# A change to a kernel

A Trainium2 kernel in Tile for eight cores. Each change is traced through the code before it is run; then its result is given, and at the end why.

## The inputs

From the reference program:

~~~python
kernel_name = 'mk_decoder_postln_d1_seqx_r2_952c42'
~~~

The reference program's inputs, by name, type and shape, before any split over the cores:

~~~text
x: bfloat16 [16, 512, 512]
ctx_1024: bfloat16 [16, 512, 512]
L0_attn_Wqkv: bfloat16 [1536, 512]
L0_attn_Wout: bfloat16 [512, 512]
L0_attn_Wgate: bfloat16 [512, 512]
L0_attn_bgate: bfloat16 [512]
L0_attn_decay_param: bfloat16 [16]
L0_ffn_w_gate: bfloat16 [1536, 512]
L0_ffn_w_up: bfloat16 [1536, 512]
L0_ffn_w_down: bfloat16 [512, 1536]
~~~

## The kernel

This version passes the check below.

~~~python
import numpy as np
import ml_dtypes
import concourse.bass as bass
import concourse.tile as tile
from concourse import mybir
from concourse.libnrt import (
    TRN2_NUM_CORES_PER_NODE,
    PhysicalAddress,
    get_dma_mask_from_physical,
    logical_to_physical_core_id,
)
BF = mybir.dt.bfloat16
F32 = mybir.dt.float32
I16 = mybir.dt.int16
U16 = mybir.dt.uint16
ALU = mybir.AluOpType
ACT = mybir.ActivationFunctionType
AX = mybir.AxisListType
NODE = TRN2_NUM_CORES_PER_NODE
PIECES = tuple((i, 1) for i in range(8))
GROUPS = [list(range(8))]
QMAX = 32767.0
def input_shard_spec():
    ax = ("core_a", "core_b", "hbm")
    return {
        "x": (ax, None, None),
        "ctx_1024": (ax, None, None),
        "L0_ffn_w_gate": (ax, None),
        "L0_ffn_w_up": (ax, None),
        "L0_ffn_w_down": (None, ax),
    }
def _plan(node):
    phys = [logical_to_physical_core_id(lg, node, trn_type="TRN2") for lg in range(NODE)]
    return {phys[lg]: (lg % 8, phys[lg - lg % 8]) for lg in range(NODE)}
def _consts():
    ident = np.eye(128, dtype=np.float32)
    p = np.arange(128)
    bones = (p[:, None] // 32 == p[None, :] // 32).astype(np.float32)
    lt = np.zeros((128, 4, 128), np.float32)
    for d in range(4):
        e = p[None, :] + 128 * d - p[:, None]
        lt[:, d, :] = np.where(e >= 0, 0.9 ** np.maximum(e, 0), 0.0)
    return np.concatenate([ident, bones, lt.reshape(128, 512)], axis=1)
def kernel(tc, ins, outs):
    nc = tc.nc
    v, s, g, pe, sy = nc.vector, nc.scalar, nc.gpsimd, nc.tensor, nc.sync
    x, ctx = ins["x"], ins["ctx_1024"]
    wqkv, wout, wgate = ins["L0_attn_Wqkv"], ins["L0_attn_Wout"], ins["L0_attn_Wgate"]
    bgate, decp = ins["L0_attn_bgate"], ins["L0_attn_decay_param"]
    fg, fu, fd = ins["L0_ffn_w_gate"], ins["L0_ffn_w_up"], ins["L0_ffn_w_down"]
    out = outs[0]
    cdram = nc.inline_tensor(_consts().astype(ml_dtypes.bfloat16), name="cbf")
    idf = nc.inline_tensor(np.eye(128, dtype=np.float32), name="cf32")
    wd_dram = nc.dram_tensor("wd_bounce", [192, 512], BF)
    gath = nc.dram_tensor("gath", [1024, 4096], BF)
    from contextlib import ExitStack
    es = ExitStack()
    with es:
        cp = es.enter_context(tc.sbuf_pool(name="const", bufs=1))
        ps_ = tc.psum_pool(name="psum", bufs=1)
        ps = ps_.__enter__()
        def mm_ps(name="mm"):
            return ps.tile([128, 512], F32, name=name, tag="mm", bufs=5)
        def tr_ps(shape, dt=BF):
            return ps.tile(shape, dt, name="trp", tag="tr", bufs=2)
        wp_ = tc.sbuf_pool(name="wts", bufs=1, side="right")
        W = wp_.__enter__()
        cb = cp.tile([128, 768], BF, name="cb")
        idn = cp.tile([128, 128], F32, name="idn")
        ones4 = cp.tile([4, 128], F32, name="ones4")
        mhalf = cp.tile([128, 8], F32, name="mhalf")
        x_tok = cp.tile([128, 8, 512], BF, name="x_tok")
        x2 = cp.tile([128, 8, 512], BF, name="x2")
        xq = W.tile([128, 4, 1024], BF, name="xq")
        eg = W.tile([128, 8, 768], BF, name="eg")
        eu = W.tile([128, 8, 768], BF, name="eu")
        ed = cp.tile([128, 6144], BF, name="ed")
        mg = W.tile([128, 768], BF, name="mg")
        mu = W.tile([128, 768], BF, name="mu")
        ap_ = tc.sbuf_pool(name="attn", bufs=1)
        A = ap_.__enter__()
        wq_nat = A.tile([128, 12, 512], BF, name="wq_nat")
        wg_nat = A.tile([128, 4, 512], BF, name="wg_nat")
        wo_nat = A.tile([128, 4, 512], BF, name="wo_nat")
        gu = A.tile([96, 4, 512], BF, name="gu")
        dn = A.tile([128, 4, 192], BF, name="dn")
        bg4 = A.tile([4, 128], BF, name="bg4")
        dc4 = A.tile([4, 4], BF, name="dc4")
        ct = A.tile([128, 8, 512], BF, name="ct")
        xr = x[:, :, :].flatten().rearrange("(t p f) -> p t f", p=128, f=512)
        wqr = wqkv[:, :].rearrange("(m p) f -> p m f", p=128)
        s.dma_start(out=cb[:], in_=cdram[:, :])
        sy.dma_start(out=x_tok[:, 0:4, :], in_=xr[:, 0:4, :])
        s.dma_start(out=dc4[:], in_=decp[:].rearrange("(m p) -> m p", p=4))
        s.dma_start(out=bg4[:], in_=bgate[:].rearrange("(m p) -> m p", p=128))
        sy.dma_start(out=wq_nat[:, 4:8, :], in_=wqr[:, 4:8, :])
        s.dma_start(out=gu[:, 0:2, :], in_=fg[:, :].rearrange("(t p) f -> p t f", p=96))
        s.dma_start(out=gu[:, 2:4, :], in_=fu[:, :].rearrange("(t p) f -> p t f", p=96))
        sy.dma_start(out=wq_nat[:, 8:12, :], in_=wqr[:, 8:12, :])
        sy.dma_start(out=wq_nat[:, 0:4, :], in_=wqr[:, 0:4, :])
        g.dma_start(out=idn[:], in_=idf[:, :])
        sy.dma_start(out=x_tok[:, 4:8, :], in_=xr[:, 4:8, :])
        sy.dma_start(out=dn[:], in_=fd[:, :].rearrange("(t p) f -> p t f", p=128))
        sy.dma_start(out=wg_nat[:], in_=wgate[:, :].rearrange("(m p) f -> p m f", p=128))
        sy.dma_start(out=wo_nat[:], in_=wout[:, :].rearrange("(m p) f -> p m f", p=128))
        g.dma_start(out=ct[:], in_=ctx[:, :, :].flatten().rearrange("(t p f) -> p t f", p=128, f=512))
        ident, bones, lt = cb[:, 0:128], cb[:, 128:256], cb[:, 256:768]
        s.preload_act_table_set("natural_log_exp_and_others")
        g.memset(ones4[:], 1.0)
        g.memset(mhalf[:], -0.5)
        LN6 = 13.815510557964274
        tiny = A.tile([128, 2], F32, name="tiny")
        g.memset(tiny[:, 0:1], 1e-30)
        g.memset(tiny[:, 1:2], LN6)
        onr = A.tile([1, 512], BF, name="onr")
        g.memset(onr[:], 1.0)
        c2t = ct
        for t in range(8):
            g.tensor_tensor(c2t[:, t, :], ct[:, t, :], ct[:, t, :], ALU.mult)
        xT = [A.tile([128, 4, 512], BF, name=f"xT{b}") for b in range(2)]
        wqT = A.tile([128, 12, 4, 128], BF, name="wqT")
        wgT = A.tile([128, 4, 4, 128], BF, name="wgT")
        woT = A.tile([128, 4, 4, 128], BF, name="woT")
        cols = A.tile([128, 8], F32, name="cols")
        dec = A.tile([128, 4], F32, name="dec")
        outT = [A.tile([128, 4, 512], BF, name=f"outT{b}") for b in range(2)]
        vT = [A.tile([128, 4, 512], BF, name=f"vT{b}") for b in range(2)]
        o2 = vT
        def cpy(eng, dst, src):
            if eng is s:
                s.copy(dst, src)
            else:
                v.tensor_copy(dst, src)
        def transpose_group(dst, srcs, eng):
            w = srcs[0].shape[0]
            pt = tr_ps([128, len(srcs) * w])
            for i, a in enumerate(srcs):
                pe.transpose(pt[:, i * w : (i + 1) * w], a, ident[0 : a.shape[0], 0 : a.shape[0]])
            cpy(eng, dst, pt[:])
        def do_xT(b, c2, eng):
            srcs = [x_tok[:, 4 * b + t, (2 * c2 + c) * 128 : (2 * c2 + c + 1) * 128] for c in range(2) for t in range(4)]
            transpose_group(xT[b][:, 2 * c2 : 2 * c2 + 2, :].rearrange("p a b -> p (a b)"), srcs, eng)
        def do_wT(dst, nat, m2, eng):
            srcs = [nat[:, m, c * 128 : (c + 1) * 128] for m in (2 * m2, 2 * m2 + 1) for c in range(4)]
            transpose_group(dst[:, 2 * m2 : 2 * m2 + 2].rearrange("p a b c -> p (a b c)"), srcs, eng)
        def do_wo(c2, eng):
            srcs = [wo_nat[:, o, (2 * c2 + c) * 128 : (2 * c2 + c + 1) * 128] for c in range(2) for o in range(4)]
            transpose_group(woT[:, 2 * c2 : 2 * c2 + 2].rearrange("p a b c -> p (a b c)"), srcs, eng)
        def do_cols():
            dcb = A.tile([4, 128], BF, name="dcb")
            g.tensor_copy(dcb[:].rearrange("p (a b) -> p a b", b=32), dc4[:].unsqueeze(2).to_broadcast([4, 4, 32]))
            pcol = tr_ps([128, 8])
            pe.transpose(pcol[:, 0:4], bg4[:], ident[0:4, 0:4])
            pe.transpose(pcol[:, 4:8], dcb[:], ident[0:4, 0:4])
            v.tensor_copy(cols[:], pcol[:])
            s.activation(dec[:], cols[:, 4:8], ACT.Exp, scale=-1.0)
            v.tensor_scalar(dec[:], dec[:], 1.0, None, ALU.add)
            v.reciprocal(dec[:], dec[:])
            v.tensor_scalar(dec[:], dec[:], 1e-8, None, ALU.max)
        def quant(src, P, n, dst):
            nb = n // 32
            mx = A.tile([P, nb], F32, name=f"mx{P}", bufs=2)
            rc = A.tile([P, nb], F32, name=f"rc{P}", bufs=2)
            wi = A.tile([P, n], I16, name=f"wi{P}", bufs=2)
            b3 = src.rearrange("p (a b) -> p a b", b=32)
            v.tensor_reduce(mx[:], b3, AX.X, ALU.max, apply_absolute_value=True)
            v.tensor_scalar(mx[:], mx[:], 1.0 / 7.0, 1e-12, ALU.mult, ALU.max)
            v.reciprocal(rc[:], mx[:])
            w3 = wi[:].rearrange("p (a b) -> p a b", b=32)
            v.tensor_tensor(w3, b3, rc[:].unsqueeze(2).to_broadcast([P, nb, 32]), ALU.mult)
            v.tensor_tensor(dst.rearrange("p (a b) -> p a b", b=32), w3, mx[:].unsqueeze(2).to_broadcast([P, nb, 32]), ALU.mult)
        guq = A.tile([96, 4, 512], BF, name="guq")
        dnq = A.tile([128, 768], BF, name="dnq")
        wdT = A.tile([96, 2, 512], BF, name="wdT")
        def do_gu(wsel, mine):
            pt = tr_ps([128, 4, 192])
            for c in range(4):
                for t in range(2):
                    pe.transpose(pt[:, c, t * 96 : (t + 1) * 96], guq[:, 2 * wsel + t, c * 128 : (c + 1) * 128], ident[0:96, 0:96])
            v.tensor_copy(
                mine[:].rearrange("p (i c k) -> p c i k", c=4, k=12),
                pt[:].rearrange("p c (i k) -> p c i k", k=12),
            )
        def do_dn():
            pt = tr_ps([96, 2, 512])
            for t in range(2):
                for h in range(4):
                    pe.transpose(pt[:, t, h * 128 : (h + 1) * 128], dnq[:, h * 192 + t * 96 : h * 192 + (t + 1) * 96], ident)
            v.tensor_copy(wdT[:], pt[:])
            sy.dma_start(out=wd_dram[:, :].rearrange("(t p) f -> p t f", p=96), in_=wdT[:])
        def proj(b, m):
            p_ = mm_ps()
            for c in range(4):
                pe.matmul(p_[:], wqT[:, m, c, :], xT[b][:, c, :], start=(c == 0), stop=(c == 3))
            return p_
        def phi(p_, nm):
            e = A.tile([128, 512], BF, name="e", bufs=3)
            r = A.tile([128, 512], BF, name="r", bufs=3)
            o = A.tile([128, 512], BF, name=nm, bufs=3)
            s.activation(e[:], p_[:], ACT.Exp)
            s.activation(r[:], p_[:], ACT.Relu)
            v.tensor_scalar(e[:], e[:], 1.0, None, ALU.min)
            v.tensor_tensor(o[:], e[:], r[:], ALU.add)
            return o
        def att_a(b, j, mid_pe=None):
            kT = phi(proj(b, 4 + j), "kT")
            pv = proj(b, 8 + j)
            s.copy(vT[b][:, j, :], pv[:])
            if mid_pe:
                mid_pe()
            qT = phi(proj(b, j), "qT")
            kv = A.tile([128, 512], BF, name="kv", bufs=2)
            rkv = A.tile([128, 512], BF, name="rkv", bufs=2)
            rks = A.tile([128, 512], BF, name="rks", bufs=2)
            qk = A.tile([128, 512], BF, name="qk", bufs=2)
            qr = A.tile([128, 512], BF, name="qr", bufs=3)
            db = dec[:, j : j + 1].to_broadcast([128, 512])
            v.tensor_tensor_scan(rks[:], db, kT[:], 0.0, ALU.mult, ALU.add)
            v.tensor_tensor(qk[:], qT[:], rks[:], ALU.mult)
            v.tensor_tensor(kv[:], kT[:], vT[b][:, j, :], ALU.mult)
            v.tensor_tensor_scan(rkv[:], db, kv[:], 0.0, ALU.mult, ALU.add)
            v.tensor_tensor(qr[:], qT[:], rkv[:], ALU.mult)
            return qk, qr
        def att_b(b, j, qk, qr):
            pd = ps.tile([128, 512], F32, name="pd", tag="pd", bufs=1)
            pe.matmul(pd[:], bones, qk[:], start=True, stop=True)
            ld = A.tile([128, 512], F32, name="ld", bufs=2)
            rd = A.tile([128, 512], BF, name="rd", bufs=2)
            s.activation(ld[:], pd[:], ACT.Ln, bias=tiny[:, 0:1])
            s.activation(ld[:], ld[:], ACT.Relu, bias=tiny[:, 1:2])
            s.activation(rd[:], ld[:], ACT.Exp, bias=tiny[:, 1:2], scale=-1.0)
            v.tensor_tensor(outT[b][:, j, :], rd[:], qr[:], ALU.mult)
        def gate(b, m):
            pg = mm_ps()
            for c in range(4):
                pe.matmul(pg[:], wgT[:, m, c, :], outT[b][:, c, :], start=(c == 0), stop=(c == 3))
            gt = A.tile([128, 512], BF, name="gt", bufs=3)
            s.activation(gt[:], pg[:], ACT.Sigmoid, bias=cols[:, m : m + 1])
            d = A.tile([128, 512], BF, name="d", bufs=2)
            v.tensor_tensor(d[:], outT[b][:, m, :], vT[b][:, m, :], ALU.subtract)
            v.tensor_tensor(d[:], d[:], gt[:], ALU.mult)
            v.tensor_tensor(o2[b][:, m, :], d[:], vT[b][:, m, :], ALU.add)
        def q_gu(t):
            quant(gu[:, t, :], 96, 512, guq[:, t, :])
        r1 = wq_nat
        def do_r1(T):
            t = T % 4
            pr = mm_ps()
            for d_ in range(t + 1):
                pe.matmul(pr[:], lt[:, d_ * 128 : (d_ + 1) * 128], c2t[:, T - d_, :], start=(d_ == 0), stop=(d_ == t))
            s.activation(r1[:, T, :], pr[:], ACT.Identity, bias=1.0)
        with tc.manual_schedule(engines={mybir.EngineType.Activation, mybir.EngineType.PE}):
            do_xT(0, 0, v)
            do_xT(0, 1, s)
            do_wT(wqT, wq_nat, 2, v)
            do_wT(wqT, wq_nat, 4, s)
            extra = {
                0: lambda: (do_wT(wqT, wq_nat, 3, v), do_wT(wqT, wq_nat, 5, s), do_wT(wqT, wq_nat, 1, v)),
                1: lambda: (do_xT(1, 0, s), do_xT(1, 1, v)),
                2: lambda: (do_wT(wgT, wg_nat, 0, s), do_r1(0), do_r1(1)),
                3: lambda: (do_wT(wgT, wg_nat, 1, s), do_r1(2), do_r1(3)),
                4: lambda: (do_wo(0, s), do_gu(0, mg), do_r1(4)),
                5: lambda: (do_wo(1, s), do_gu(1, mu), do_r1(5)),
                6: lambda: (do_dn(), do_r1(6), do_r1(7)),
            }
            pend = None
            for n in range(8):
                b, j = n // 4, n % 4
                if n == 0:
                    st_ = att_a(b, j, lambda: (do_cols(), do_wT(wqT, wq_nat, 0, v)))
                else:
                    st_ = att_a(b, j)
                if n < 4:
                    q_gu(n)
                if n == 4:
                    quant(dn[:].rearrange("p a b -> p (a b)"), 128, 768, dnq[:])
                if pend is not None:
                    att_b(*pend)
                if n in extra:
                    extra[n]()
                pend = (b, j) + st_
            gate_order = [(b, m) for b in range(2) for m in range(4)]
            att_b(*pend)
            s.preload_act_table_set("sigmoid_and_others")
            for b, m in gate_order:
                gate(b, m)
        with tc.collective(replica_groups=GROUPS, shared_outs=[eg[:], eu[:], ed[:]], sems=3) as cc:
            cc.remote_dma_broadcast_einops(eg[:], mg[:], remote_sem=cc.sems[0], repeat="R p f -> S p R f")
            cc.remote_dma_broadcast_einops(eu[:], mu[:], remote_sem=cc.sems[1], repeat="R p f -> S p R f")
            cc.remote_dma_broadcast_einops(
                ed[:], wd_dram[:, :].rearrange("(i k) f -> i (k f)", k=12), remote_sem=cc.sems[2], repeat="R i f -> S (R i) f"
            )
            cc.wait_inc(cc.sems[0], 16, acquire=[eg[:]])
            cc.wait_inc(cc.sems[1], 16, acquire=[eu[:]])
            cc.wait_inc(cc.sems[2], 16, acquire=[ed[:]])
        xm = cp.tile([128, 512], I16, name="xm")
        am2 = cp.tile([128, 2], F32, name="am2")
        RS = 512.0 ** -0.5
        for T in range(8):
            b, t = T // 4, T % 4
            py = mm_ps()
            for c in range(4):
                pe.matmul(py[:], o2[b][:, c, t * 128 : (t + 1) * 128], woT[:, c].rearrange("p a b -> p (a b)"), start=(c == 0), stop=False)
            pe.matmul(py[:], ident, x_tok[:, T, :], start=False, stop=True)
            def sm(nm, w=1):
                return A.tile([128, w], F32, name=nm, bufs=4)
            hs, hq, nm, nv, ee, rs, nb = [sm(n_) for n_ in ("hs", "hq", "nm", "nv", "ee", "rs", "nb")]
            junk = A.tile([128, 512], BF, name="junk", bufs=2)
            s.activation(junk[:], py[:], ACT.Copy, accum_out=hs[:])
            s.activation(junk[:], py[:], ACT.Square, scale=RS, accum_out=hq[:])
            v.tensor_scalar(nm[:], hs[:], -1.0 / 512.0, None, ALU.mult)
            v.scalar_tensor_tensor(nv[:], nm[:], nm[:], hq[:], ALU.mult, ALU.subtract)
            v.tensor_scalar(ee[:], nv[:], -1e-5, 1e-10, ALU.mult, ALU.add)
            y = A.tile([128, 512], F32, name="y", bufs=3)
            v.scalar_tensor_tensor(y[:], py[:], nm[:], r1[:, T, :], ALU.add, ALU.mult)
            st2, mv2 = sm("st2", 6), sm("mv2", 2)
            v.bn_stats(st2[:], y[:])
            v.bn_aggr(mv2[:], st2[:])
            v.tensor_tensor(ee[:], ee[:], mv2[:, 1:2], ALU.add)
            g.tensor_tensor(rs[:], ee[:], mhalf[:, 0:1], ALU.pow)
            v.scalar_tensor_tensor(nb[:], mv2[:, 0:1], -1.0, rs[:], ALU.mult, ALU.mult)
            s.activation(x2[:, T, :], y[:], ACT.Identity, bias=nb[:], scale=rs[:])
            if T == 7:
                v.tensor_reduce(am2[:, 0:1], xm[:].bitcast(BF), AX.X, ALU.max)
                v.tensor_reduce(am2[:, 1:2], x2[:, T, :], AX.X, ALU.max, apply_absolute_value=True)
            elif T == 0:
                v.tensor_scalar(xm[:], x2[:, T, :].bitcast(I16), 0x7FFF, None, ALU.bitwise_and)
            else:
                xa = A.tile([128, 512], I16, name="xa", bufs=2)
                v.tensor_scalar(xa[:], x2[:, T, :].bitcast(I16), 0x7FFF, None, ALU.bitwise_and)
                v.tensor_tensor(xm[:].bitcast(BF), xm[:].bitcast(BF), xa[:].bitcast(BF), ALU.max)
            if t % 2 == 1:
                pt = tr_ps([128, 4, 256])
                for c in range(4):
                    for t_ in range(2):
                        pe.transpose(pt[:, c, t_ * 128 : (t_ + 1) * 128], x2[:, T - 1 + t_, c * 128 : (c + 1) * 128], ident)
                cpy(v if T == 7 else s, xq[:, :, (T - 1) * 128 : (T + 1) * 128], pt[:])
        ap_.__exit__(None, None, None)
        ps_.__exit__(None, None, None)
        F = es.enter_context(tc.sbuf_pool(name="ffn", bufs=1))
        G = F.tile([128, 8, 12, 128], BF, name="G")
        U = F.tile([128, 8, 12, 128], BF, name="U")
        ps = es.enter_context(tc.psum_pool(name="psum2", bufs=1))
        def gmax(stat, n, nm):
            pt = ps.tile([n, 128], F32, name="gm", tag="sm", bufs=2)
            pe.transpose(pt[:], stat, idn[:])
            lm = cp.tile([n, 1], F32, name=f"lm{nm}")
            v.tensor_reduce(lm[:], pt[:], AX.X, ALU.max)
            al = cp.tile([n, 8], F32, name=f"al{nm}")
            with tc.collective(replica_groups=GROUPS, shared_outs=[al[:]], sems=1) as cc:
                inc = cc.remote_dma_broadcast_einops(al[:], lm[:], remote_sem=cc.sems[0], repeat="R p f -> S p (R f)")
                cc.wait_inc(cc.sems[0], inc, acquire=[al[:]])
            gm = cp.tile([n, 1], F32, name=f"gq{nm}")
            v.tensor_reduce(gm[:], al[:], AX.X, ALU.max)
            dg = cp.tile([n, n], F32, name=f"dg{nm}")
            v.tensor_scalar(dg[:], idn[0:n, 0:n], gm[:], None, ALU.mult)
            pb = ps.tile([128, n], F32, name="gb", tag="sm", bufs=2)
            pe.matmul(pb[:], ones4[0:n, :], dg[:], start=True, stop=True)
            return pb
        def scl(nm):
            return cp.tile([128, 1], F32, name=nm)
        mx2 = gmax(am2[:], 2, "x")
        sx, rx, t0 = scl("sx"), scl("rx"), scl("t0")
        v.tensor_reduce(t0[:], mx2[:], AX.X, ALU.max)
        v.tensor_scalar(sx[:], t0[:], 1.0 / QMAX, 1e-12, ALU.mult, ALU.max)
        v.reciprocal(rx[:], sx[:])
        fp1_ = tc.sbuf_pool(name="ffn1", bufs=1)
        F1 = fp1_.__enter__()
        for b in range(2):
            for c2 in range(2):
                xi = F1.tile([128, 2, 512], I16, name="xi", tag="sp", bufs=2)
                sl = xq[:, 2 * c2 : 2 * c2 + 2, b * 512 : (b + 1) * 512]
                v.tensor_scalar(xi[:], sl, rx[:], None, ALU.mult)
                v.tensor_copy(sl, xi[:])
        def ffn_mm(w, k):
            p_ = ps.tile([128, 8, 128], F32, name="mm2", tag="mm2", bufs=3)
            for b in range(2):
                for c in range(4):
                    lhs = w[:].rearrange("p R f -> p (R f)")[:, c * 12 + k :: 48]
                    pe.matmul(p_[:, 4 * b : 4 * b + 4].rearrange("p a b -> p (a b)"), lhs, xq[:, c, b * 512 : (b + 1) * 512], start=(c == 0), stop=(c == 3))
            return p_
        R = F1.tile([128, 4, 8, 256], BF, name="R")
        s4 = cp.tile([128, 4], F32, name="s4")
        def rmax(dst, src, src2=None):
            v.tensor_tensor(dst, dst if src2 is None else src2, src, ALU.max)
        def fold(h, widths):
            q = R[:, 2 * h : 2 * h + 2].rearrange("p i a b -> p i (a b)")
            for w in widths:
                v.tensor_tensor(q[:, :, 0:w], q[:, :, 0:w], q[:, :, w : 2 * w], ALU.max)
            if widths[-1] == 128:
                v.tensor_reduce(s4[:, 2 * h : 2 * h + 2], q[:, :, 0:128], AX.X, ALU.max)
        def pair(X, kp):
            return X[:, :, 2 * kp : 2 * kp + 2, :].rearrange("p t k f -> p t (k f)")
        def absmask(dst, src):
            v.tensor_scalar(dst.bitcast(I16), src.bitcast(I16), 0x7FFF, None, ALU.bitwise_and)
        Fs = {}
        def gate_part(kp):
            Ga = R[:, 0] if kp == 0 else F1.tile([128, 8, 256], BF, name="Ga", bufs=2)[:]
            Fa = F1.tile([128, 8, 256], BF, name="Fa", bufs=6)[:]
            for i in range(2):
                p_ = ffn_mm(eg, 2 * kp + i)
                s.copy(G[:, :, 2 * kp + i, :], p_[:])
                if kp == 0:
                    h_ = slice(i * 128, (i + 1) * 128)
                    absmask(Ga[:, :, h_], G[:, :, i, :])
                    s.activation(Fa[:, :, h_], G[:, :, i, :], ACT.Silu, scale=sx[:])
                    absmask(Fa[:, :, h_], Fa[:, :, h_])
            if kp:
                s.activation(Fa, pair(G, kp), ACT.Silu, scale=sx[:])
                absmask(Ga, pair(G, kp))
                rmax(R[:, 0], Ga)
                absmask(Fa, Fa)
            if kp == 1:
                rmax(R[:, 1], Fa, Fs[0])
            elif kp:
                rmax(R[:, 1], Fa)
            Fs[kp] = Fa
        def up_part(kp):
            Fa = Fs[kp]
            if kp < 5:
                Ua = R[:, 2] if kp == 0 else F1.tile([128, 8, 256], BF, name="Ua", tag="Ga", bufs=2)[:]
                for i in range(2):
                    p_ = ffn_mm(eu, 2 * kp + i)
                    s.copy(U[:, :, 2 * kp + i, :], p_[:])
                    if kp < 4:
                        s.activation(Ua[:, :, i * 128 : (i + 1) * 128], p_[:], ACT.Abs)
                if kp >= 4:
                    absmask(Ua, pair(U, kp))
                if kp == 0:
                    v.tensor_tensor(R[:, 3], Fa, Ua, ALU.mult)
                else:
                    Pa = F1.tile([128, 8, 256], BF, name="Pa", tag="sp", bufs=2)
                    v.tensor_tensor(Pa[:], Fa, Ua, ALU.mult)
                    rmax(R[:, 2], Ua)
                    rmax(R[:, 3], Pa[:])
                if kp == 4:
                    fold(1, (1024,))
            else:
                for i in range(2):
                    p_ = ffn_mm(eu, 2 * kp + i)
                    s.copy(U[:, :, 2 * kp + i, :], p_[:])
                    Ua = F1.tile([128, 8, 128], BF, name="Ua1", tag="Ga", bufs=2)
                    absmask(Ua[:], U[:, :, 2 * kp + i, :])
                    Pa = F1.tile([128, 8, 128], BF, name="Pa1", tag="sp", bufs=2)
                    v.tensor_tensor(Pa[:], Fa[:, :, i * 128 : (i + 1) * 128], Ua[:], ALU.mult)
                    q = R[:, 2:4].rearrange("p i a b -> p i (a b)")
                    rmax(q[:, 0, 0:1024], Ua[:].rearrange("p a b -> p (a b)"))
                    rmax(q[:, 1, 0:1024], Pa[:].rearrange("p a b -> p (a b)"))
                fold(1, (512, 256, 128))
        def row(nm, n=2):
            return cp.tile([128, n], F32, name=nm)
        for kp in range(6):
            gate_part(kp)
        fold(0, (1024, 512, 256, 128))
        m2 = gmax(s4[:, 0:2], 2, "g")
        ta, sca, rca = row("ta"), row("sca"), row("rca")
        rg, kf = scl("rg"), scl("kf")
        v.tensor_scalar(ta[:], m2[:], 1.0 / QMAX, None, ALU.mult)
        v.tensor_scalar(ta[:, 0:1], ta[:, 0:1], sx[:], None, ALU.mult)
        v.tensor_scalar(sca[:], ta[:], 1e-12, None, ALU.max)
        v.reciprocal(rca[:], sca[:])
        sgc, sfc = sca[:, 0:1], sca[:, 1:2]
        v.tensor_scalar(rg[:], rca[:, 0:1], sx[:], None, ALU.mult)
        v.tensor_scalar(kf[:], rca[:, 1:2], sgc, 1.0 / 65536.0, ALU.mult, ALU.mult)
        def chain_a(T):
            v.tensor_scalar(G[:, T].bitcast(I16), G[:, T], rg[:], None, ALU.mult)
        Bs = {}
        def chain_b(T):
            S_ = F.tile([128, 12, 128], F32, name="S_", bufs=2)
            B_ = F.tile([128, 12, 128], U16, name="B_", bufs=6)
            s.activation(S_[:], G[:, T].bitcast(I16), ACT.Sigmoid, scale=sgc)
            s.activation(B_[:], S_[:], ACT.Copy, scale=65536.0)
            Bs[T] = B_
        def chain_c(T):
            gi = G[:, T].bitcast(I16)
            v.tensor_tensor(G[:, T], gi, Bs[T][:], ALU.mult)
            v.tensor_scalar(gi, G[:, T], kf[:], None, ALU.mult)
        for kp in range(4):
            up_part(kp)
        for T in range(2):
            chain_a(T)
            chain_b(T)
        up_part(4)
        for T in range(2, 5):
            chain_a(T)
            chain_b(T)
        up_part(5)
        for T in range(5, 6):
            chain_a(T)
            chain_b(T)
        mb = gmax(s4[:, 2:4], 2, "u")
        tb, scb, rcb = row("tb"), row("scb"), row("rcb")
        ru, ko = scl("ru"), scl("ko")
        v.tensor_scalar(tb[:], mb[:], sx[:], 1.0 / QMAX, ALU.mult, ALU.mult)
        v.tensor_scalar(scb[:], tb[:], 1e-12, None, ALU.max)
        v.reciprocal(rcb[:], scb[:])
        rso = rcb[:, 1:2]
        v.tensor_scalar(ru[:], rcb[:, 0:1], sx[:], None, ALU.mult)
        v.tensor_scalar(ko[:], rso, sfc, scb[:, 0:1], ALU.mult, ALU.mult)
        dhi = cp.tile([128, 128], BF, name="dhi")
        dlo = cp.tile([128, 128], BF, name="dlo")
        rhi = cp.tile([128, 1], BF, name="rhi")
        rlo = cp.tile([128, 1], F32, name="rlo")
        ep3 = cp.tile([128, 1], F32, name="ep3")
        def diag():
            v.tensor_copy(rhi[:], rso)
            v.tensor_tensor(rlo[:], rso, rhi[:], ALU.subtract)
            v.tensor_scalar(dhi[:], ident, rso, None, ALU.mult)
            v.tensor_scalar(dlo[:], ident, rlo[:], None, ALU.mult)
            v.tensor_scalar(ep3[:], rso, rso, 1e-5, ALU.mult, ALU.mult)
        for T in range(4):
            chain_c(T)
        for T in range(6, 8):
            chain_a(T)
            chain_b(T)
        fp1_.__exit__(None, None, None)
        wp_.__exit__(None, None, None)
        recv_pool = es.enter_context(tc.sbuf_pool(name="recv", bufs=1, side="right"))
        recv = [recv_pool.tile([128, 7, n_, 512], BF, name=f"recv{i}") for i, (_, n_) in enumerate(PIECES)]
        O = x_tok
        gcc = es.enter_context(tc.collective(replica_groups=GROUPS, shared_outs=[r_[:] for r_ in recv], sems=len(PIECES) + 1))
        plans = [_plan(0), _plan(1)]
        of = out[:, :, :].flatten().rearrange("(r t p f) -> r p t f", r=8, p=128, f=512)
        def gather(i):
            t0, n = PIECES[i]
            sem = gcc.sems[i]
            for arm in tc.SwitchCoreId([mybir.EngineType.Pool, mybir.EngineType.SP], n=2 * NODE):
                plan = plans[arm.node_id_4 & 1]
                me = arm.pa.phys
                rank, root = plan[me]
                if rank:
                    pa = PhysicalAddress.from_phys(root)
                    gcc.remote_dma(
                        recv[i][:, rank - 1, :, :].rearrange("p a b -> p (a b)"),
                        O[:, t0 : t0 + n, :].rearrange("p a b -> p (a b)"),
                        remote_sem=sem,
                        pid=pa.pnc,
                        routing_id=pa.rid,
                        dma_engine_mask=get_dma_mask_from_physical(me, root),
                    )
                else:
                    inc = sum(
                        bin(get_dma_mask_from_physical(p_, root)).count("1")
                        for p_, (r_, root_) in plan.items()
                        if root_ == root and r_
                    )
                    sy.dma_start(out=of[0][:, t0 : t0 + n, :], in_=O[:, t0 : t0 + n, :])
                    gcc.wait_inc(sem, inc, acquire=[recv[i][:]])
                    for t in range(t0, t0 + n):
                        sy.dma_start(
                            out=of[1:8][:, :, t, :].rearrange("r p f -> p r f"),
                            in_=recv[i][:, :, t - t0, :],
                        )
        def down(T, ob):
            p_ = ps.tile([128, 512], F32, name="dn", tag="mm2", bufs=3)
            late = T >= 4
            if not late:
                pe.matmul(p_[:], dhi[:], x2[:, T, :], start=True, stop=False)
                pe.matmul(p_[:], dlo[:], x2[:, T, :], start=False, stop=False)
            for k in range(12):
                pe.matmul(p_[:], ob[:, k, :], ed[:, k * 512 : (k + 1) * 512], start=(late and k == 0), stop=(k == 11))
            if late:
                y = F.tile([128, 512], F32, name="y3", bufs=2)
                v.scalar_tensor_tensor(y[:], p_[:], scb[:, 1:2], x2[:, T, :], ALU.mult, ALU.add)
                p_ = y
            st = F.tile([128, 6], F32, name="st3", bufs=4)
            mv = F.tile([128, 2], F32, name="mv3", bufs=4)
            v.bn_stats(st[:], p_[:])
            v.bn_aggr(mv[:], st[:])
            ee = F.tile([128, 1], F32, name="ee3", bufs=4)
            if late:
                v.tensor_scalar(ee[:], mv[:, 1:2], 1e-5, None, ALU.add)
            else:
                v.tensor_tensor(ee[:], mv[:, 1:2], ep3[:], ALU.add)
            rs = F.tile([128, 1], F32, name="rs3", bufs=4)
            g.tensor_tensor(rs[:], ee[:], mhalf[:, 0:1], ALU.pow)
            nb = F.tile([128, 1], F32, name="nb3", bufs=4)
            v.scalar_tensor_tensor(nb[:], mv[:, 0:1], -1.0, rs[:], ALU.mult, ALU.mult)
            s.activation(O[:, T, :], p_[:], ACT.Identity, bias=nb[:], scale=rs[:])
            for i, (t0, n) in enumerate(PIECES):
                if t0 + n - 1 == T:
                    gather(i)
        def tail(T, ui_eng, oi_eng, ob_eng):
            C_ = U[:, T].bitcast(I16)
            if ui_eng is s:
                s.activation(C_, U[:, T], ACT.Copy, scale=ru[:])
            else:
                v.tensor_scalar(C_, U[:, T], ru[:], None, ALU.mult)
            v.tensor_tensor(U[:, T], G[:, T].bitcast(I16), C_, ALU.mult)
            if oi_eng is s:
                s.activation(C_, U[:, T], ACT.Copy, scale=ko[:])
            else:
                v.tensor_scalar(C_, U[:, T], ko[:], None, ALU.mult)
            cpy(ob_eng, U[:, T], C_)
        for T in range(8):
            tail(T, v if T in (0, 6, 7) else s, v, v if T == 7 else s)
            if T == 0:
                diag()
            if T + 4 < 8:
                chain_c(T + 4)
            down(T, U[:, T])
        done = gcc.remote_sem_update_broadcast(gcc.sems[-1]).ins
        gcc.wait_inc(gcc.sems[-1], done.remote_sem_inc(), acquire=[r_[:] for r_ in recv], block_collective=True)
~~~

## The check

Each version is built for the chip and then run in the instruction-level simulator with its race detector on. The run must end, and the outputs must be finite and agree with the reference within bounds. A version can fail by a data race, a semaphore race, a deadlock, NaN or inf, wrong values, a read of memory that it has not written, or a refusal by the build. The simulator fills memory that was never written with NaN and refuses most reads of bytes that still belong to an earlier tile. Tile gives a tile its slot at its first write; tiles of one tag take their slots in the order in which the code first writes them, while other ready work may be reordered; a deadlock over slots is found when the kernel is built.

## Change 1, to the kernel above

~~~diff
--- before.py
+++ after.py
@@ -341,25 +341,41 @@
         G = F.tile([128, 8, 12, 128], BF, name="G")
         U = F.tile([128, 8, 12, 128], BF, name="U")
         ps = es.enter_context(tc.psum_pool(name="psum2", bufs=1))
-        def gmax(stat, n, nm):
+        def gmax(stat, n, nm, f1=None, f2=None, f3=None):
             pt = ps.tile([n, 128], F32, name="gm", tag="sm", bufs=2)
             pe.transpose(pt[:], stat, idn[:])
             lm = cp.tile([n, 1], F32, name=f"lm{nm}")
+            if f1:
+                f1()
             v.tensor_reduce(lm[:], pt[:], AX.X, ALU.max)
             al = cp.tile([n, 8], F32, name=f"al{nm}")
             with tc.collective(replica_groups=GROUPS, shared_outs=[al[:]], sems=1) as cc:
                 inc = cc.remote_dma_broadcast_einops(al[:], lm[:], remote_sem=cc.sems[0], repeat="R p f -> S p (R f)")
                 cc.wait_inc(cc.sems[0], inc, acquire=[al[:]])
+            if f2:
+                f2()
             gm = cp.tile([n, 1], F32, name=f"gq{nm}")
             v.tensor_reduce(gm[:], al[:], AX.X, ALU.max)
             dg = cp.tile([n, n], F32, name=f"dg{nm}")
             v.tensor_scalar(dg[:], idn[0:n, 0:n], gm[:], None, ALU.mult)
             pb = ps.tile([128, n], F32, name="gb", tag="sm", bufs=2)
             pe.matmul(pb[:], ones4[0:n, :], dg[:], start=True, stop=True)
+            if f3:
+                f3()
             return pb
+        wrm = cp.tile([128, 2], F32, name="wrm")
+        def warm_pe(dep, n):
+            wps = ps.tile([128, 512], F32, name="wps", tag="sm", bufs=2)
+            for _ in range(n):
+                pe.matmul(wps[:], ident, dep, start=True, stop=True)
+        def warm_act(func, dep):
+            s.activation(wrm[:, 0:1], dep, func)
         def scl(nm):
             return cp.tile([128, 1], F32, name=nm)
         mx2 = gmax(am2[:], 2, "x")
+        g.memset(wrm[:], 0.0)
+        warm_act(ACT.Silu, am2[:, 0:1])
+        warm_pe(x2[:, 7, :], 24)
         sx, rx, t0 = scl("sx"), scl("rx"), scl("t0")
         v.tensor_reduce(t0[:], mx2[:], AX.X, ALU.max)
         v.tensor_scalar(sx[:], t0[:], 1.0 / QMAX, 1e-12, ALU.mult, ALU.max)
@@ -368,7 +384,7 @@
         F1 = fp1_.__enter__()
         for b in range(2):
             for c2 in range(2):
-                xi = F1.tile([128, 2, 512], I16, name="xi", tag="sp", bufs=2)
+                xi = F1.tile([128, 2, 512], I16, name="xi", tag="UP", bufs=2)
                 sl = xq[:, 2 * c2 : 2 * c2 + 2, b * 512 : (b + 1) * 512]
                 v.tensor_scalar(xi[:], sl, rx[:], None, ALU.mult)
                 v.tensor_copy(sl, xi[:])
@@ -395,7 +411,7 @@
             v.tensor_scalar(dst.bitcast(I16), src.bitcast(I16), 0x7FFF, None, ALU.bitwise_and)
         Fs = {}
         def gate_part(kp):
-            Ga = R[:, 0] if kp == 0 else F1.tile([128, 8, 256], BF, name="Ga", bufs=2)[:]
+            Ga = R[:, 0] if kp == 0 else F1.tile([128, 8, 256], BF, name="Ga", tag="UP", bufs=2)[:]
             Fa = F1.tile([128, 8, 256], BF, name="Fa", bufs=6)[:]
             for i in range(2):
                 p_ = ffn_mm(eg, 2 * kp + i)
@@ -415,53 +431,27 @@
             elif kp:
                 rmax(R[:, 1], Fa)
             Fs[kp] = Fa
-        def up_part(kp):
-            Fa = Fs[kp]
-            if kp < 5:
-                Ua = R[:, 2] if kp == 0 else F1.tile([128, 8, 256], BF, name="Ua", tag="Ga", bufs=2)[:]
-                for i in range(2):
-                    p_ = ffn_mm(eu, 2 * kp + i)
-                    s.copy(U[:, :, 2 * kp + i, :], p_[:])
-                    if kp < 4:
-                        s.activation(Ua[:, :, i * 128 : (i + 1) * 128], p_[:], ACT.Abs)
-                if kp >= 4:
-                    absmask(Ua, pair(U, kp))
-                if kp == 0:
-                    v.tensor_tensor(R[:, 3], Fa, Ua, ALU.mult)
-                else:
-                    Pa = F1.tile([128, 8, 256], BF, name="Pa", tag="sp", bufs=2)
-                    v.tensor_tensor(Pa[:], Fa, Ua, ALU.mult)
-                    rmax(R[:, 2], Ua)
-                    rmax(R[:, 3], Pa[:])
-                if kp == 4:
-                    fold(1, (1024,))
-            else:
-                for i in range(2):
-                    p_ = ffn_mm(eu, 2 * kp + i)
-                    s.copy(U[:, :, 2 * kp + i, :], p_[:])
-                    Ua = F1.tile([128, 8, 128], BF, name="Ua1", tag="Ga", bufs=2)
-                    absmask(Ua[:], U[:, :, 2 * kp + i, :])
-                    Pa = F1.tile([128, 8, 128], BF, name="Pa1", tag="sp", bufs=2)
-                    v.tensor_tensor(Pa[:], Fa[:, :, i * 128 : (i + 1) * 128], Ua[:], ALU.mult)
-                    q = R[:, 2:4].rearrange("p i a b -> p i (a b)")
-                    rmax(q[:, 0, 0:1024], Ua[:].rearrange("p a b -> p (a b)"))
-                    rmax(q[:, 1, 0:1024], Pa[:].rearrange("p a b -> p (a b)"))
-                fold(1, (512, 256, 128))
+        UP = {}
+        def up_mm(kp, act_abs):
+            UP_ = R[:, 2:4] if kp == 0 else F1.tile([128, 2, 8, 256], BF, name="UP", tag="UP", bufs=2)[:]
+            UP[kp] = UP_
+            for i in range(2):
+                p_ = ffn_mm(eu, 2 * kp + i)
+                s.copy(U[:, :, 2 * kp + i, :], p_[:])
+                if act_abs:
+                    s.activation(UP_[:, 0, :, i * 128 : (i + 1) * 128], p_[:], ACT.Abs)
+            if not act_abs:
+                absmask(UP_[:, 0], pair(U, kp))
+        def up_p(kp):
+            v.tensor_tensor(UP[kp][:, 1], Fs[kp], UP[kp][:, 0], ALU.mult)
+        def up_r(kp):
+            if kp:
+                rmax(R[:, 2:4], UP[kp])
         def row(nm, n=2):
             return cp.tile([128, n], F32, name=nm)
-        for kp in range(6):
-            gate_part(kp)
-        fold(0, (1024, 512, 256, 128))
-        m2 = gmax(s4[:, 0:2], 2, "g")
         ta, sca, rca = row("ta"), row("sca"), row("rca")
         rg, kf = scl("rg"), scl("kf")
-        v.tensor_scalar(ta[:], m2[:], 1.0 / QMAX, None, ALU.mult)
-        v.tensor_scalar(ta[:, 0:1], ta[:, 0:1], sx[:], None, ALU.mult)
-        v.tensor_scalar(sca[:], ta[:], 1e-12, None, ALU.max)
-        v.reciprocal(rca[:], sca[:])
         sgc, sfc = sca[:, 0:1], sca[:, 1:2]
-        v.tensor_scalar(rg[:], rca[:, 0:1], sx[:], None, ALU.mult)
-        v.tensor_scalar(kf[:], rca[:, 1:2], sgc, 1.0 / 65536.0, ALU.mult, ALU.mult)
         def chain_a(T):
             v.tensor_scalar(G[:, T].bitcast(I16), G[:, T], rg[:], None, ALU.mult)
         Bs = {}
@@ -475,28 +465,9 @@
             gi = G[:, T].bitcast(I16)
             v.tensor_tensor(G[:, T], gi, Bs[T][:], ALU.mult)
             v.tensor_scalar(gi, G[:, T], kf[:], None, ALU.mult)
-        for kp in range(4):
-            up_part(kp)
-        for T in range(2):
-            chain_a(T)
-            chain_b(T)
-        up_part(4)
-        for T in range(2, 5):
-            chain_a(T)
-            chain_b(T)
-        up_part(5)
-        for T in range(5, 6):
-            chain_a(T)
-            chain_b(T)
-        mb = gmax(s4[:, 2:4], 2, "u")
         tb, scb, rcb = row("tb"), row("scb"), row("rcb")
         ru, ko = scl("ru"), scl("ko")
-        v.tensor_scalar(tb[:], mb[:], sx[:], 1.0 / QMAX, ALU.mult, ALU.mult)
-        v.tensor_scalar(scb[:], tb[:], 1e-12, None, ALU.max)
-        v.reciprocal(rcb[:], scb[:])
         rso = rcb[:, 1:2]
-        v.tensor_scalar(ru[:], rcb[:, 0:1], sx[:], None, ALU.mult)
-        v.tensor_scalar(ko[:], rso, sfc, scb[:, 0:1], ALU.mult, ALU.mult)
         dhi = cp.tile([128, 128], BF, name="dhi")
         dlo = cp.tile([128, 128], BF, name="dlo")
         rhi = cp.tile([128, 1], BF, name="rhi")
@@ -508,11 +479,60 @@
             v.tensor_scalar(dhi[:], ident, rso, None, ALU.mult)
             v.tensor_scalar(dlo[:], ident, rlo[:], None, ALU.mult)
             v.tensor_scalar(ep3[:], rso, rso, 1e-5, ALU.mult, ALU.mult)
-        for T in range(4):
-            chain_c(T)
-        for T in range(6, 8):
-            chain_a(T)
-            chain_b(T)
+        msch = es.enter_context(tc.manual_schedule(engines={mybir.EngineType.Activation, mybir.EngineType.DVE}))
+        for kp in range(6):
+            gate_part(kp)
+        warm_act(ACT.Sigmoid, wrm[:, 1:2])
+        up_mm(0, True)
+        up_p(0)
+        fold(0, (1024, 512, 256, 128))
+        up_mm(1, True)
+        up_mm(2, True)
+        up_mm(3, True)
+        def g1():
+            up_p(1)
+            up_r(1)
+        def g2():
+            up_p(2)
+            up_r(2)
+        m2 = gmax(s4[:, 0:2], 2, "g", g1, g2, lambda: up_p(3))
+        v.tensor_scalar(ta[:], m2[:], 1.0 / QMAX, None, ALU.mult)
+        v.tensor_scalar(ta[:, 0:1], ta[:, 0:1], sx[:], None, ALU.mult)
+        v.tensor_scalar(sca[:], ta[:], 1e-12, None, ALU.max)
+        v.reciprocal(rca[:], sca[:])
+        up_r(3)
+        v.tensor_scalar(rg[:], rca[:, 0:1], sx[:], None, ALU.mult)
+        v.tensor_scalar(kf[:], rca[:, 1:2], sgc, 1.0 / 65536.0, ALU.mult, ALU.mult)
+        up_mm(4, True)
+        chain_a(0)
+        chain_a(1)
+        up_p(4)
+        up_r(4)
+        up_mm(5, False)
+        chain_a(2)
+        up_p(5)
+        up_r(5)
+        chain_b(0)
+        chain_b(1)
+        chain_b(2)
+        fold(1, (1024, 512, 256, 128))
+        def u1():
+            chain_a(3)
+            chain_a(4)
+            chain_c(0)
+            chain_b(3)
+            chain_b(4)
+        def u2():
+            chain_a(5)
+            chain_b(5)
+            chain_c(1)
+        mb = gmax(s4[:, 2:4], 2, "u", u1, u2, lambda: chain_c(2))
+        v.tensor_scalar(tb[:], mb[:], sx[:], 1.0 / QMAX, ALU.mult, ALU.mult)
+        v.tensor_scalar(scb[:], tb[:], 1e-12, None, ALU.max)
+        v.reciprocal(rcb[:], scb[:])
+        v.tensor_scalar(ru[:], rcb[:, 0:1], sx[:], None, ALU.mult)
+        v.tensor_scalar(ko[:], rso, sfc, scb[:, 0:1], ALU.mult, ALU.mult)
+        warm_pe(R[:, 2, 0:2, :].rearrange("p a b -> p (a b)"), 30)
         fp1_.__exit__(None, None, None)
         wp_.__exit__(None, None, None)
         recv_pool = es.enter_context(tc.sbuf_pool(name="recv", bufs=1, side="right"))
@@ -551,15 +571,21 @@
                             out=of[1:8][:, :, t, :].rearrange("r p f -> p r f"),
                             in_=recv[i][:, :, t - t0, :],
                         )
-        def down(T, ob):
+        DN = {}
+        LATE = (0, 4, 5, 6, 7)
+        def down(T):
+            ob = U[:, T]
             p_ = ps.tile([128, 512], F32, name="dn", tag="mm2", bufs=3)
-            late = T >= 4
+            late = T in LATE
             if not late:
                 pe.matmul(p_[:], dhi[:], x2[:, T, :], start=True, stop=False)
                 pe.matmul(p_[:], dlo[:], x2[:, T, :], start=False, stop=False)
             for k in range(12):
                 pe.matmul(p_[:], ob[:, k, :], ed[:, k * 512 : (k + 1) * 512], start=(late and k == 0), stop=(k == 11))
-            if late:
+            DN[T] = p_
+        def ln_a(T):
+            p_ = DN[T]
+            if T in LATE:
                 y = F.tile([128, 512], F32, name="y3", bufs=2)
                 v.scalar_tensor_tensor(y[:], p_[:], scb[:, 1:2], x2[:, T, :], ALU.mult, ALU.add)
                 p_ = y
@@ -568,36 +594,74 @@
             v.bn_stats(st[:], p_[:])
             v.bn_aggr(mv[:], st[:])
             ee = F.tile([128, 1], F32, name="ee3", bufs=4)
-            if late:
+            if T in LATE:
                 v.tensor_scalar(ee[:], mv[:, 1:2], 1e-5, None, ALU.add)
             else:
                 v.tensor_tensor(ee[:], mv[:, 1:2], ep3[:], ALU.add)
             rs = F.tile([128, 1], F32, name="rs3", bufs=4)
             g.tensor_tensor(rs[:], ee[:], mhalf[:, 0:1], ALU.pow)
+            DN[T] = (p_, mv, rs)
+        def ln_b(T):
+            p_, mv, rs = DN[T]
             nb = F.tile([128, 1], F32, name="nb3", bufs=4)
             v.scalar_tensor_tensor(nb[:], mv[:, 0:1], -1.0, rs[:], ALU.mult, ALU.mult)
             s.activation(O[:, T, :], p_[:], ACT.Identity, bias=nb[:], scale=rs[:])
             for i, (t0, n) in enumerate(PIECES):
                 if t0 + n - 1 == T:
                     gather(i)
-        def tail(T, ui_eng, oi_eng, ob_eng):
+        def ui(T, eng):
             C_ = U[:, T].bitcast(I16)
-            if ui_eng is s:
+            if eng is s:
                 s.activation(C_, U[:, T], ACT.Copy, scale=ru[:])
             else:
                 v.tensor_scalar(C_, U[:, T], ru[:], None, ALU.mult)
+        def tail(T, ob_eng):
+            C_ = U[:, T].bitcast(I16)
             v.tensor_tensor(U[:, T], G[:, T].bitcast(I16), C_, ALU.mult)
-            if oi_eng is s:
-                s.activation(C_, U[:, T], ACT.Copy, scale=ko[:])
-            else:
-                v.tensor_scalar(C_, U[:, T], ko[:], None, ALU.mult)
+            v.tensor_scalar(C_, U[:, T], ko[:], None, ALU.mult)
             cpy(ob_eng, U[:, T], C_)
-        for T in range(8):
-            tail(T, v if T in (0, 6, 7) else s, v, v if T == 7 else s)
-            if T == 0:
-                diag()
-            if T + 4 < 8:
-                chain_c(T + 4)
-            down(T, U[:, T])
+            down(T)
+        ui(0, v)
+        ui(1, s)
+        tail(0, v)
+        diag()
+        chain_a(6)
+        tail(1, s)
+        chain_b(6)
+        ui(2, v)
+        tail(2, s)
+        chain_c(3)
+        chain_a(7)
+        ui(3, s)
+        ln_a(0)
+        tail(3, s)
+        ln_b(0)
+        chain_b(7)
+        chain_c(4)
+        ln_a(1)
+        ui(4, v)
+        tail(4, s)
+        ln_b(1)
+        chain_c(5)
+        ui(5, s)
+        ln_a(2)
+        tail(5, s)
+        ln_b(2)
+        ui(6, v)
+        chain_c(6)
+        ln_a(3)
+        tail(6, s)
+        ln_b(3)
+        chain_c(7)
+        ui(7, v)
+        tail(7, v)
+        ln_a(4)
+        ln_b(4)
+        ln_a(5)
+        ln_b(5)
+        ln_a(6)
+        ln_b(6)
+        ln_a(7)
+        ln_b(7)
         done = gcc.remote_sem_update_broadcast(gcc.sems[-1]).ins
         gcc.wait_inc(gcc.sems[-1], done.remote_sem_inc(), acquire=[r_[:] for r_ in recv], block_collective=True)
~~~

### Trace

1. The diff in order.
 - `gmax` gains hooks `f1`, `f2`, `f3`. New `wrm` [128,2] F32, `warm_pe` (tile `wps`, PSUM tag "sm"), `warm_act`.
 - `xi` and `Ga` move to tag "UP".
 - `up_part` becomes `up_mm`, `up_p`, `up_r`, with tile `UP` [128,2,8,256]. Tags "sp" and "Ga" vanish.
 - The gate, up and chain calls move under `manual_schedule` for Activation and DVE.
 - `down` is split into `down`, `ln_a`, `ln_b`; `LATE` gains 0. The tail loop is unrolled by hand.

2. PSUM. "mm2" tiles are 8*128*4 = 4096 bytes, two banks, times 3 = 6 banks. "sm" has 2 slots of one bank, and `wps` [128,512] F32 is exactly 2048 bytes. The total is 8 banks, the same as before.

3. Do the "sm" slots rotate safely? First writes run gm_x, gb_x, wps, gm_g, gb_g, gm_u, gb_u, wps. Slot 0: gm_x, wps, gb_g, gb_u. Slot 1: gb_x, gm_g, gm_u, wps. gm_x is last read by the `lm` reduce, before the first `wps`. gm_g takes gb_x's slot after `t0` has read it; gb_u takes gb_g's after `ta`; the last `wps` takes gm_u's after its `lm` reduce. gb_u, read by `tb`, stays in the other slot. No tile waits on a read that needs its own successor.

4. Are the warm operations legal and their inputs written? `warm_pe(x2[:, 7, :], 24)` has a [128,512] bf16 moving operand and stationary `ident`, each matmul with `start=True`. The Trainium skill (TensorE page) says matmuls start and complete in program order, so repeated writes to one bank are ordered; nothing reads the result. `R[:, 2, 0:2, :]` is 2*256 = 512 columns, written by then, and F1 closes after this read. `wrm[:, 1:2]` is covered by `g.memset(wrm[:], 0.0)`; `am2` was written in the T == 7 branch. Column 0 is never read.

5. SBUF. Old F1 tags "Ga" and "sp" held 2*4096 + 2*4096 = 16384 bytes. "UP" is 2*2*8*256*2 = 16384. Only `wrm` is added, so growth is tiny.

6. Does tag "UP" deadlock with two slots? First writes: four `xi`, Ga1 to Ga5, UP1 to UP5.
 - Ga tiles are written and consumed on DVE in order.
 - UP1 and UP2 fill both slots. `up_mm(3)` comes before `up_r(1)`, so on ACT the Abs into UP3 stalls until UP1 is released. DVE meanwhile needs, in order, `up_p(0)`, `fold(0)`, then `g1`: `up_p(1)` and `up_r(1)`, whose inputs come from ACT's earlier `up_mm(0)` and `up_mm(1)`. UP1 is released without anything after the stall, and ACT resumes.
 - UP4 needs UP2, released by `up_r(2)` in `g2`. Before that DVE does the `lm` reduce, which needs the PE transpose of `s4`, ready after `fold(0)`. The three "mm2" slots drain as ACT reads them, and ACT's UP3 work needs only `up_r(1)`.
 - UP5 is first written by DVE `absmask`, after `up_r(3)` released UP3.
 No cycle arises.

7. Values of the up reduction. kp = 0 writes `R[:, 2]` by Abs and `R[:, 3]` by `up_p(0)`; `up_r(0)` does nothing. For kp 1 to 5, `rmax(R[:, 2:4], UP[kp])` takes both halves over shape [128,2,8,256], both contiguous. kp = 5 masks `pair(U, 5)`, the full 256 columns. `fold(1, (1024, 512, 256, 128))` reduces 2048 to 128 and fills `s4[:, 2:4]` before the "u" transpose. `Fa` has bufs=6 for six live tiles. This equals the old maximum.

8. Do chain operations precede their inputs? `rg`, `kf` and `sca` are computed before `chain_a(0)`. chain_a/b: 0 to 2 before `fold(1)`; 3 and 4 in `u1`; 5 in `u2`; 6 and 7 in the tail, each a before b. chain_c: 0 in `u1`, 1 in `u2`, 2 in `f3`, 3 before `tail(3)`, 4 to 7 each before its tail and after its `chain_b`. `B_` has six slots: B6 needs B0, freed by `chain_c(0)`; B7 needs B1, freed by `chain_c(1)`. Both frees are earlier in order.

9. The quantising tail. `ui(T)` precedes `tail(T)` for all eight T, and `ru` and `ko` are ready before `ui(0, v)`. `diag()` follows `tail(0)`: is `dhi` read unwritten? T = 0 is in `LATE`, so `down(0)` skips `dhi` and `dlo` and starts at k = 0. T = 1, 2, 3 come after `diag()`, and `ln_a(1)` reads `ep3` later still. In `ln_a(0)` the late form scales by `scb[:, 1:2]`, adds `x2` and uses 1e-5, which matches the other late tiles.

10. Can "mm2" deadlock among the `dn` tiles? dn0, dn1, dn2 take the three slots. dn3 needs dn0, freed by `ln_a(0)` before `tail(3)`. dn4 needs dn1, whose last read is the ACT write of `O` in `ln_b(1)`, traced after `tail(4)`. PE therefore stalls at dn4. ACT, after the copy of `tail(4)`, proceeds to `ln_b(1)`, needing DVE's `nb` and Pool's pow from `ln_a(1)`; DVE's `tail(4)` work needs no result of dn4. The stall ends. dn5 with `ln_b(2)` and dn6 with `ln_b(3)` go the same way. dn7 waits for dn4's read in `ln_a(4)`, which follows DVE's copy in `tail(7, v)` and needs only the already issued dn4. All stalls are one-way.

11. Small tiles. `y3` has two slots; uses are T = 0, 4, 5, 6, 7, each closed by its `ln_b` before the second next. At most two `mv3` or `rs3` are open of four. Gathers run 0 to 7 in the order of `ln_b`, so semaphore `gcc.sems[i]` and its increment count are unchanged. A root's blocked Pool delays only that core; its senders do not wait on its DVE.

12. Pool and context order. `msch` is entered after `ps`, before `recv_pool` and `gcc`, so it unwinds last-in first-out. The collectives now lie inside the manual block, but the visible control blocks name only Pool and SP, outside the manual set. `recv` reuses F1 and W bytes after R, UP and xq have their last accesses, as Tile's releases require.

13. The riskiest new access is the UP3 write on ACT ahead of `up_r(1)`; it is closed by `g1`, whose DVE work needs only earlier ACT output. The dn4 stall closes by `ln_b(1)`. No fault emerged; the remaining doubt is builder behaviour with collectives under manual scheduling. The forecast is a pass.

Verdict before the run: it passes the check (chance of passing: 85 in 100).

### Result

The version passed the check.

## Why change 1 passed

A near version produced NaN or inf:

~~~text
concourse.bass_interp.WorkerFailure: Worker process crashed during simulation: 2 (exit code 1), 3 (exit code 1), 4 (exit code 1), 7 (exit code 1), 8 (exit code 1)
Worker 2 raised bass_rust.NonfiniteError: G_1213 has 4229 nan elements, 6.45294189453125%
(The other workers' errors are in this exception's `raised`, and on stderr.)
~~~

From that version to this one:

~~~diff
--- before.py
+++ after.py
@@ -533,5 +533,5 @@
         v.tensor_scalar(ru[:], rcb[:, 0:1], sx[:], None, ALU.mult)
         v.tensor_scalar(ko[:], rso, sfc, scb[:, 0:1], ALU.mult, ALU.mult)
-        warm_pe(G[:, 0:1, 0:4, :].rearrange("p t k f -> p (t k f)"), 14)
+        warm_pe(R[:, 2, 0:2, :].rearrange("p a b -> p (a b)"), 30)
         fp1_.__exit__(None, None, None)
         wp_.__exit__(None, None, None)
~~~

The place most easily broken is the second `warm_pe`, whose product nothing reads but whose operand is still read as bf16. The passing version feeds it `R[:, 2, 0:2, :]`. That slice holds bf16 maxima of `Abs` or `absmask` values, partly folded, all finite and written before the `"u"` `gmax`. So 30 matmuls read ordinary numbers.

The near version fed it `G[:, 0:1, 0:4, :]`. By then `u1` has run `chain_c(0)`, whose last line writes `gi`, the `bitcast(I16)` of `G[:, T]`. Those bytes are int16 quantised integers. Read through the bf16 tile, an integer from -127 to -1 has the pattern 0xFF81 to 0xFFFF, which is a NaN.

The message names `G_1213` with 4229 NaN elements, 6.45294189453125%. That makes 65536 elements, which is 128 partitions times 4*128 columns: exactly the warm operand. A whole `G[:, T]` read would be 196608. The message names no instruction, but the `warm_pe` line is the only one that differs and the version without the `G` operand passes, so the reader is this matmul. The rule comes from the message: a NaN operand of such a matmul ends the run even if its product is dead. Elsewhere the printed lines read these integers through `bitcast(I16)`.

The slot order holds too: `g1` frees UP1 for UP3, and `ln_b(1)` frees dn1 for dn4.

On a chip. No chip run of this version is shown, and a pass in the simulator leaves that open.

The trace in hindsight. The forecast was right. Steps 6 and 10 decided it, and their slot chains recount correctly. Step 4 checked that the warm operand was written and legal and that the product is unread, but never whether the operand's bits are finite as bf16, which is what the near version broke.

Step 11 is false in "A root's blocked Pool delays only that core": the `wait_inc` in `gather` holds no engine; later accesses of `recv[i]` wait. Step 12 is false in "The collectives now lie inside the manual block": the `eg`/`eu`/`ed` broadcast and `gmax` for `"x"` come before `msch`; `"g"`, `"u"` and `gcc` lie inside.

Step 13's doubt about collectives under manual scheduling, a guess about the builder, is settled by the pass.

To carry over. When a warm-up or dummy matmul is added, check which dtype its operand bytes hold at that moment: a buffer rewritten through an int16 bitcast can read as bf16 NaN and stop the simulator even though the product is never used.
